# A change to a kernel

A Trainium2 kernel in Tile for eight cores. Each change is traced through the code before it is run; then its result is given, and at the end why.

## The inputs

From the reference program:

~~~python
kernel_name = 'mk_seq_postln_d1_jaxref_r4_80aa3b'
~~~

The reference program's inputs, by name, type and shape, before any split over the cores:

~~~text
L0_attn_x: bfloat16 [8, 512, 256]
L0_attn_ln1_w: bfloat16 [256]
L0_attn_ln1_b: bfloat16 [256]
L0_attn_Wqk: bfloat16 [64, 256]
L0_attn_bqk: bfloat16 [64]
L0_attn_Wv: bfloat16 [512, 256]
L0_attn_bv: bfloat16 [512]
L0_attn_Wg: bfloat16 [512, 256]
L0_attn_bg: bfloat16 [512]
L0_attn_Wo: bfloat16 [256, 512]
L0_attn_bo: bfloat16 [256]
L0_attn_ln2_w: bfloat16 [256]
L0_attn_ln2_b: bfloat16 [256]
L0_attn_gamma: bfloat16 [4, 64]
L0_attn_beta: bfloat16 [4, 64]
L0_attn_pos_emb: bfloat16 [65]
L0_ffn_Wfc_s: bfloat16 [256, 1024]
L0_ffn_bfc_s: bfloat16 [1024]
L0_ffn_Wproj_s: bfloat16 [1024, 256]
L0_ffn_bproj_s: bfloat16 [256]
L0_ffn_Wr: bfloat16 [256, 8]
L0_ffn_Wfc: bfloat16 [8, 256, 1024]
L0_ffn_bfc: bfloat16 [8, 1024]
L0_ffn_Wproj: bfloat16 [8, 1024, 256]
L0_ffn_bproj: bfloat16 [8, 256]
~~~

## The kernel

This version passes the check below.

~~~python
import contextlib
import numpy as np
import ml_dtypes
import concourse.bass as bass
from concourse import mybir
AF = mybir.ActivationFunctionType
OP = mybir.AluOpType
BF = mybir.dt.bfloat16
F32 = mybir.dt.float32
F16 = mybir.dt.float16
U32 = mybir.dt.uint32
I32 = mybir.dt.int32
E = mybir.EngineType
def input_shard_spec():
    return {"L0_attn_x": (("core_a", "core_b", "hbm"), None, None)}
def _consts():
    P = 128
    r = np.arange(P)
    ident = np.eye(P, dtype=np.float32)
    swap = np.where(r < 64, r, 64 + (r - 64 + 32) % 64)
    perm = np.zeros((P, P), np.float32)
    perm[swap, r] = 1.0
    ff = (r[:, None] % 64 == r[None, :] % 64).astype(np.float32)
    flip = np.zeros((P, P), np.float32)
    flip[r, (r // 64) * 64 + 63 - r % 64] = 1.0
    ones = np.ones((P, P), np.float32)
    ut = (r[:, None] < r[None, :]).astype(np.float32)
    half = 32
    pos = np.arange(512, dtype=np.float32)
    inv = (np.float32(10000.0) ** (-np.arange(half, dtype=np.float32) / np.float32(half))).astype(np.float32)
    sinu = pos[:, None] * inv[None, :]
    sin, cos = np.sin(sinu).T, np.cos(sinu).T
    cs = np.concatenate([cos, cos, -sin, sin], 0)
    a = np.concatenate([ident, perm], 1).astype(ml_dtypes.bfloat16)
    cen = np.eye(256, dtype=np.float32) - np.float32(1 / 256)
    cen = np.concatenate([cen[:P], cen[P:]], 1)
    b = np.concatenate([ff, flip, cs, ones, ut, cen], 1).astype(ml_dtypes.bfloat16)
    iota2 = np.broadcast_to(np.arange(1024)[None], (P, 1024))
    iotat = np.broadcast_to(np.arange(512)[None], (P, 512))
    aux = np.zeros((P, 4, 4))
    aux[:, :, 0] = r[:, None] + 128 * np.arange(4)[None]
    h = np.concatenate([iota2, iotat, aux.reshape(P, 16)], 1).astype(np.float16)
    iota8 = np.broadcast_to(np.arange(8)[None], (P, 8))
    slotid = r[:, None] + 128 * np.arange(8)[None]
    f = np.concatenate([iota8, slotid], 1).astype(np.float32)
    return a, b, h, f
def kernel(tc, ins, outs):
    nc = tc.nc
    out = outs[0]
    I = {k.replace("L0_attn_", "").replace("L0_ffn_", "f_"): v for k, v in ins.items()}
    cd = [nc.inline_tensor(v, name=f"k_consts{i}") for i, v in enumerate(_consts())]
    rdram = nc.dram_tensor("k_rel", [1, 128], BF)
    V, S, G, T = nc.vector, nc.scalar, nc.gpsimd, nc.tensor
    def row2(ap):
        return ap.rearrange("(r c) -> r c", c=128)
    with (
        tc.sbuf_pool(name="w", bufs=1) as wp,
        tc.sbuf_pool(name="sb", bufs=2) as sb,
        tc.psum_pool(name="ps", bufs=1) as ps,
        contextlib.ExitStack() as es,
    ):
        def W(shape, dt, name):
            return wp.tile(shape, dt, name=name)
        def mm(shape=(128, 512), dt=F32):
            return ps.tile(list(shape), dt, name="mm", tag="mm", bufs=4)
        def tp(shape=(128, 1024), dt=BF):
            return ps.tile(list(shape), dt, name="tp", tag="tp", bufs=2)
        es.enter_context(tc.manual_schedule())
        vecA = W([32, 128], BF, "vecA")
        V.memset(vecA[:], 0.0)
        wu = W([128, 512], BF, "wu")
        V.memset(wu[:], 0.0)
        brow = W([1, 1024], BF, "brow")
        neghalf = W([128, 4], F32, "neghalf")
        G.memset(neghalf[:], -0.5)
        q, q2 = nc.sync, nc.scalar
        x = W([128, 4, 256], BF, "x")
        ca = W([128, 256], BF, "ca")
        pe = W([1, 65], BF, "pe")
        wqk = W([128, 256], BF, "wqk")
        wv = W([128, 4, 256], BF, "wv")
        wg = W([128, 4, 256], BF, "wg")
        wo = W([128, 2, 512], BF, "wo")
        w2 = W([128, 256], BF, "w2")
        cb = W([128, 1536], BF, "cb")
        xs = I["x"][0].rearrange("(c p) d -> p c d", p=128)
        q.dma_start(out=x[:, 0:2, :], in_=xs[:, 0:2, :])
        q2.dma_start(out=ca[:], in_=cd[0][:, :])
        q.dma_start(out=x[:, 2:4, :], in_=xs[:, 2:4, :])
        q.dma_start(out=wqk[:], in_=bass.AP(tensor=I["Wqk"], offset=0, ap=[[0, 2], [256, 64], [1, 256]]))
        q2.dma_start(out=vecA[9:11], in_=row2(I["ln1_w"]))
        q2.dma_start(out=vecA[11:13], in_=row2(I["ln1_b"]))
        q2.dma_start(out=vecA[0:1, 0:64], in_=I["bqk"][None, :])
        q.dma_start(out=vecA[1:5, 0:64], in_=I["gamma"][:, :])
        q.dma_start(out=vecA[5:9, 0:64], in_=I["beta"][:, :])
        q.dma_start(out=wv[:], in_=I["Wv"].rearrange("(c p) d -> p c d", p=128))
        q.dma_start(out=vecA[13:17], in_=row2(I["bg"]))
        q.dma_start(out=vecA[17:19], in_=row2(I["bo"]))
        S.preload_act_table_set("silu_and_others")
        ident, perm = ca[:, 0:128], ca[:, 128:256]
        q.dma_start(out=wg[:], in_=I["Wg"].rearrange("(c p) d -> p c d", p=128))
        q.dma_start(out=cb[:], in_=cd[1][:, :])
        q.dma_start(out=pe[:], in_=I["pos_emb"][None, :])
        q.dma_start(out=w2[:], in_=I["ln2_w"][None, :].to_broadcast([128, 256]))
        q.dma_start(out=brow[0:1, 0:512], in_=I["bv"][None, :])
        q.dma_start(out=wo[:], in_=I["Wo"].rearrange("(c p) d -> p c d", p=128))
        ff, flip, cs = cb[:, 0:128], cb[:, 128:256], cb[:, 256:768]
        ones, ut, cen = cb[:, 768:896], cb[:, 896:1024], cb[:, 1024:1536].rearrange("p (k d) -> p k d", k=2)
        b2 = W([128, 256], BF, "b2")
        q.dma_start(out=b2[:], in_=I["ln2_b"][None, :].to_broadcast([128, 256]))
        rel = W([1, 128], BF, "rel")
        G.tensor_copy(rel[:], pe[:, 32:33].to_broadcast([1, 128]))
        G.tensor_copy(rel[:, 63:96], pe[:, 0:33])
        G.tensor_copy(rel[:, 31:63], pe[:, 32:0:-1])
        q.dma_start(out=rdram[0:1, 0:128], in_=rel[:, 0:128])
        vecB = W([88, 128], BF, "vecB")
        q.dma_start(out=vecB[64:72], in_=row2(I["f_bfc_s"]))
        q.dma_start(out=vecB[0:64], in_=I["f_bfc"].rearrange("e (r c) -> (e r) c", c=128))
        q.dma_start(out=vecB[72:88], in_=I["f_bproj"].rearrange("e (r c) -> (e r) c", c=128))
        hank = W([128, 64], BF, "hank")
        q.dma_start(out=hank[:], in_=bass.AP(tensor=rdram, offset=0, ap=[[0, 2], [1, 64], [1, 64]]))
        q.dma_start(out=brow[0:1, 768:1024], in_=I["f_bproj_s"][None, :])
        wr = W([128, 2, 8], BF, "wr")
        q.dma_start(out=wr[:], in_=I["f_Wr"].rearrange("(c p) e -> p c e", p=128))
        ch = W([128, 1552], F16, "ch")
        cf = W([128, 16], F32, "cf")
        iota, iotat, aux = ch[:, 0:1024], ch[:, 1024:1536], ch[:, 1536:1552].rearrange("p (c a) -> p c a", c=4)
        iota8, slotid = cf[:, 0:8], cf[:, 8:16]
        wfc, wpj = [], []
        srcs = [(I["f_Wfc_s"], I["f_Wproj_s"])] + [(I["f_Wfc"][e], I["f_Wproj"][e]) for e in range(8)]
        for e in range(9):
            a = W([128, 2, 1024], BF, f"wfc{e}")
            q.dma_start(out=a[:], in_=srcs[e][0].rearrange("(c p) h -> p c h", p=128))
            if e == 0:
                q.dma_start(out=cf[:], in_=cd[3][:, :])
                q.dma_start(out=ch[:], in_=cd[2][:, :])
            b = W([128, 8, 256], BF, f"wpj{e}")
            q.dma_start(out=b[:], in_=srcs[e][1].rearrange("(c p) h -> p c h", p=128))
            wfc.append(a)
            wpj.append(b)
        big = W([128, 8, 1024], BF, "big")
        vg = W([128, 8, 512], BF, "vg")
        xga = W([128, 2, 1536], BF, "xga")
        yTa = W([128, 2, 1536], BF, "yTa")
        yte = [W([128, 2, 512], BF, f"yte{i}") for i in range(3)]
        def bn(c, src, st, mv):
            V.bn_stats(st[:, c, :], src)
            V.bn_aggr(mv[:, c, :], st[:, c, :])
        def rstd(mv, cs_):
            n = cs_.stop - cs_.start
            ve = sb.tile([128, n], F32, name="ve", bufs=4)
            V.tensor_scalar(ve[:], mv[:, cs_, 1], 1e-5, None, OP.add)
            rs = sb.tile([128, n], F32, name="rs", bufs=8)
            G.tensor_tensor(rs[:], ve[:], neghalf[:, 0:n], OP.pow)
            return rs
        def transp(dst, blocks, idn, eng):
            t = tp()
            for n, b in enumerate(blocks):
                T.transpose(t[:, 128 * n : 128 * n + 128], b, ident if idn is None else idn)
            eng(dst, t[:, : 128 * len(blocks)])
        def flat(t):
            return t[:].rearrange("p a b -> p (a b)")
        def warm(n, after=None):
            p = tp((128, 512), F32)
            if after is not None:
                T.matmul(p[0:2, 0:2], after, after, start=True, stop=True)
            for _ in range(n):
                T.matmul(p[:], wu[:, 0:128], wu[:], start=True, stop=True)
        warm(10)
        st = W([128, 4, 6], F32, "st1")
        mv = W([128, 4, 2], F32, "mv1")
        xn = W([128, 4, 256], BF, "xn")
        rss = []
        for h in range(2):
            for c in (2 * h, 2 * h + 1):
                bn(c, x[:, c, :], st, mv)
            rss.append(rstd(mv, slice(2 * h, 2 * h + 2)))
        wqkT = W([128, 2, 128], BF, "wqkT")
        transp(flat(wqkT), [wqk[:, 128 * k : 128 * k + 128] for k in range(2)], perm, S.copy)
        wvT = W([128, 2, 512], BF, "wvT")
        transp(flat(wvT), [wv[:, j, 128 * k : 128 * k + 128] for k in range(2) for j in range(4)], None, S.copy)
        for c in range(4):
            V.tensor_scalar(xn[:, c, :], x[:, c, :], mv[:, c, 0:1], rss[c // 2][:, c % 2 : c % 2 + 1], OP.subtract, OP.mult)
            if c == 1:
                V.tensor_copy(vecA[0:9, 64:96], vecA[0:9, 32:64])
                V.tensor_copy(vecA[0:9, 96:128], vecA[0:9, 0:32])
        cA = W([128, 32], F32, "cA")
        xT = W([128, 2, 512], BF, "xT")
        t = tp()
        T.transpose(t[:, 0:32], vecA[:], ident[0:32, 0:32])
        V.tensor_copy(cA[:], t[:, 0:32])
        for k in range(2):
            t = tp((128, 512))
            for c in range(4):
                T.transpose(t[:, 128 * c : 128 * c + 128], xn[:, c, 128 * k : 128 * k + 128], ident)
            if k == 0:
                V.tensor_scalar(xT[:, k, :], t[:], cA[:, 9 + k : 10 + k], cA[:, 11 + k : 12 + k], OP.mult, OP.add)
            else:
                S.activation(xT[:, k, :], t[:], AF.Identity, scale=cA[:, 9 + k : 10 + k], bias=cA[:, 11 + k : 12 + k])
        im = W([128, 2, 512], BF, "im")
        G.tensor_copy(im[:, :, 0:256], cen)
        G.tensor_tensor(im[:, :, 256:512], cen, w2[:, None, :].to_broadcast([128, 2, 256]), OP.mult)
        bob = W([128, 2], BF, "bob")
        G.tensor_copy(bob[:], cA[:, 17:19])
        u_ps = mm()
        for k in range(2):
            T.matmul(u_ps[:], wqkT[:, k, :], xT[:, k, :], start=k == 0, stop=k == 1)
        u = W([128, 512], BF, "u")
        S.activation(u[:], u_ps[:], AF.Silu, bias=cA[:, 0:1])
        TT = {}
        def head(h):
            tt = W([128, 512], BF, f"T{h}")
            V.tensor_scalar(tt[:], u[:], cA[:, 1 + h : 2 + h], cA[:, 5 + h : 6 + h], OP.mult, OP.add)
            V.tensor_tensor(tt[:], tt[:], cs, OP.mult)
            TT[h] = tt
        v = vg[:, 0:4, :]
        gT = vg[:, 4:8, :]
        def val(c):
            p = mm()
            for k in range(2):
                T.matmul(p[:], xT[:, k, 128 * c : 128 * c + 128], wvT[:, k, :], start=k == 0, stop=False)
            T.matmul(p[:], ones[0:1, :], brow[:, 0:512], start=False, stop=True)
            S.activation(v[:, c, :], p[:], AF.Silu)
        wgT = W([128, 2, 512], BF, "wgT")
        def gate(j):
            p = mm()
            for k in range(2):
                T.matmul(p[:], wgT[:, k, 128 * j : 128 * j + 128], xT[:, k, :], start=k == 0, stop=k == 1)
            S.activation(gT[:, j, :], p[:], AF.Silu, bias=cA[:, 13 + j : 14 + j])
        transp(flat(wgT), [wg[:, j, 128 * k : 128 * k + 128] for k in range(2) for j in range(4)], None, V.tensor_copy)
        head(2)
        val(0)
        val(1)
        head(0)
        kf = W([128, 512], BF, "kf")
        kfp = mm()
        T.matmul(kfp[:], ff, TT[2][:], start=True, stop=True)
        val(2)
        S.copy(kf[:], kfp[:])
        head(3)
        val(3)
        bias = W([128, 128], F32, "bias")
        V.memset(bias[:], -1e30)
        bp = tp((128, 64), F32)
        T.matmul(bp[:], flip, hank[:], start=True, stop=True)
        V.tensor_copy(bias[0:64, 0:64], bp[0:64])
        V.tensor_copy(bias[64:128, 64:128], bp[64:128])
        p = mm()
        for c in range(4):
            s_ = slice(128 * c, 128 * c + 128)
            T.matmul(p[:, s_], kf[:, s_], TT[0][:, s_], start=True, stop=True)
        z = W([128, 4, 128], F32, "z")
        V.scalar_tensor_tensor(z[:], p[:].rearrange("p (a b) -> p a b", a=4), 1.0 / 64, bias[:, None, :].to_broadcast([128, 4, 128]), OP.mult, OP.add)
        at = W([128, 4, 128], BF, "at")
        V.scalar_tensor_tensor(at[:], z[:], 0.0, z[:], OP.max, OP.mult)
        lk = W([128, 4, 128], BF, "lk")
        p = mm()
        for c in range(4):
            s_ = slice(128 * c, 128 * c + 128)
            T.matmul(p[:, s_], TT[3][:, s_], ff, start=True, stop=True)
        S.copy(flat(lk), p[:])
        gate(0)
        kvp = mm()
        for c in range(4):
            T.matmul(kvp[:], lk[:, c, :], v[:, c, :], start=c == 0, stop=c == 3)
        kv = W([128, 512], BF, "kv")
        S.mul(kv[:], kvp[:], 1.0 / 512)
        head(1)
        woT = W([128, 4, 512], BF, "woT")
        def wot(j):
            p = tp((128, 512), F32)
            for k in range(2):
                T.matmul(p[:], wo[:, k, 128 * j : 128 * j + 128], im[:, k, :], start=k == 0, stop=k == 1)
            S.copy(woT[:, j, :], p[:])
        for j in range(1, 4):
            gate(j)
        wot(0)
        wot(1)
        S.preload_act_table_set("gelu_apprx_tanh_and_others")
        gd = W([128, 4, 512], BF, "gd")
        for j in range(4):
            p = mm()
            T.matmul(p[:], kv[:, 128 * j : 128 * j + 128], TT[1][:], start=True, stop=False)
            for c in range(4):
                T.matmul(p[:, 128 * c : 128 * c + 128], v[:, c, 128 * j : 128 * j + 128], at[:, c, :], start=False, stop=c == 3)
            V.tensor_tensor(gd[:, j, :], p[:], gT[:, j, :], OP.mult)
            if j < 2:
                wot(2 + j)
        p = tp((1, 512), F32)
        for k in range(2):
            T.matmul(p[:], bob[:, k : k + 1], im[:, k, :], start=k == 0, stop=k == 1)
        brow2 = W([1, 512], BF, "brow2")
        S.copy(brow2[:], p[:])
        cB = W([128, 88], F32, "cB")
        t = tp()
        T.transpose(t[:, 0:88], vecB[:], ident[0:88, 0:88])
        S.copy(cB[:], t[:, 0:88])
        xb = W([128, 4, 256], F32, "xb")
        G.tensor_tensor(xb[:], x[:], b2[:, None, :].to_broadcast([128, 4, 256]), OP.add)
        x2 = wv
        x2T = wvT
        y1 = W([128, 4, 256], F32, "y1")
        sq = W([128, 256], F32, "sq")
        st2, mv2 = W([128, 4, 6], F32, "st2"), W([128, 4, 2], F32, "mv2")
        st3, mv3 = W([128, 4, 6], F32, "st3"), W([128, 4, 2], F32, "mv3")
        rsq, rs3, aos = [None] * 2, [None] * 2, [None] * 4
        def outproj(c):
            ao = aos[c] = mm()
            for j in range(4):
                T.matmul(ao[:], gd[:, j, 128 * c : 128 * c + 128], woT[:, j, :], start=j == 0, stop=False)
            T.matmul(ao[:], ones[0:1, :], brow2[:], start=False, stop=True)
            if c % 2:
                S.activation(sq[:], ao[:, 0:256], AF.Square, scale=1.0 / 16, accum_out=mv2[:, c, 1:2])
            else:
                bn(c, ao[:, 0:256], st2, mv2)
        def resid(c):
            V.scalar_tensor_tensor(y1[:, c, :], aos[c][:, 256:512], rsq[c // 2][:, c % 2 : c % 2 + 1], xb[:, c, :], OP.mult, OP.add)
        def norm(c):
            V.tensor_scalar(x2[:, c, :], y1[:, c, :], mv3[:, c, 0:1], rs3[c // 2][:, c % 2 : c % 2 + 1], OP.subtract, OP.mult)
        def x2t(h):
            t = tp((128, 2, 256))
            for i in range(2):
                for k in range(2):
                    T.transpose(t[:, k, 128 * i : 128 * i + 128], x2[:, 2 * h + i, 128 * k : 128 * k + 128], ident)
            S.copy(x2T[:, :, 256 * h : 256 * h + 256], t[:])
        outproj(0)
        outproj(1)
        rsq[0] = rstd(mv2, slice(0, 2))
        outproj(2)
        outproj(3)
        resid(0)
        resid(1)
        rsq[1] = rstd(mv2, slice(2, 4))
        warm(6)
        bn(0, y1[:, 0, :], st3, mv3)
        bn(1, y1[:, 1, :], st3, mv3)
        rs3[0] = rstd(mv3, slice(0, 2))
        resid(2)
        resid(3)
        warm(4, rsq[1][:])
        bn(2, y1[:, 2, :], st3, mv3)
        norm(0)
        norm(1)
        warm(3, rs3[0][:])
        x2t(0)
        bn(3, y1[:, 3, :], st3, mv3)
        rs3[1] = rstd(mv3, slice(2, 4))
        norm(2)
        norm(3)
        warm(4)
        x2t(1)
        lg = tp((128, 4, 8), F32)
        for c in range(4):
            for k in range(2):
                T.matmul(lg[:, c, :], x2T[:, k, 128 * c : 128 * c + 128], wr[:, k, :], start=k == 0, stop=k == 1)
        hs = big[:, 0:4, :].rearrange("p a (b f) -> p (a b) f", f=512)
        def shared_fc(j):
            p = mm()
            for k in range(2):
                T.matmul(p[:], wfc[0][:, k, 128 * j : 128 * j + 128], x2T[:, k, :], start=k == 0, stop=k == 1)
            S.activation(hs[:, j, :], p[:], AF.Gelu_apprx_tanh, bias=cB[:, 64 + j : 65 + j])
        for j in range(5):
            shared_fc(j)
        mx = W([128, 4, 8], F32, "mx")
        mi = W([128, 4, 8], U32, "mi")
        for c in range(4):
            V.max(mx[:, c, :], lg[:, c, :])
        for c in range(4):
            V.max_index(mi[:, c, :], mx[:, c, :], lg[:, c, :])
        ef = W([128, 4, 2], F32, "ef")
        V.tensor_copy(ef[:], mi[:, :, 0:2])
        i8 = iota8[:, None, None, :].to_broadcast([128, 4, 2, 8])
        eb = ef[:, :, :, None].to_broadcast([128, 4, 2, 8])
        mk = W([128, 2, 4, 2, 8], BF, "mk")
        V.tensor_tensor(mk[:, 0], i8, eb, OP.is_equal)
        V.tensor_tensor(mk[:, 1], i8, eb, OP.is_gt)
        sel = W([128, 2, 4, 8], BF, "sel")
        mkf = mk[:].rearrange("p t c i e -> p (t c) i e")
        V.tensor_tensor(sel[:].rearrange("p t c e -> p (t c) e"), mkf[:, :, 0, :], mkf[:, :, 1, :], OP.add)
        d = W([128, 4], F32, "d")
        V.tensor_tensor(d[:], mx[:, :, 0], mx[:, :, 1], OP.subtract)
        th = W([128, 4], F32, "th")
        S.activation(th[:], d[:], AF.Tanh, scale=0.5)
        rk = tp((128, 6, 8), F32)
        for c in range(4):
            for c2 in range(4):
                T.matmul(rk[:, c, :], ones, sel[:, 1, c2, :], start=c2 == 0, stop=False)
            for c2 in range(c):
                T.matmul(rk[:, c, :], ones, sel[:, 0, c2, :], start=False, stop=False)
            T.matmul(rk[:, c, :], ut, sel[:, 0, c, :], start=False, stop=True)
        for c in range(4):
            T.matmul(rk[:, 4:6, :], ones, sel[:, :, c, :], start=c == 0, stop=c == 3)
        tmp = W([128, 4, 2, 8], F32, "tmp")
        V.tensor_tensor(tmp[:], mk[:, 0], rk[:, 0:4, None, :].to_broadcast([128, 4, 2, 8]), OP.mult)
        sl = W([128, 4, 2], F32, "sl")
        V.tensor_reduce(sl[:], tmp[:], axis=mybir.AxisListType.X, op=OP.add)
        ssum, sdif = W([128, 4], F32, "ssum"), W([128, 4], F32, "sdif")
        V.tensor_tensor(ssum[:], sl[:, :, 0], sl[:, :, 1], OP.add)
        G.tensor_copy(aux[:, :, 1], sl[:, :, 0])
        G.tensor_copy(aux[:, :, 2], th[:])
        G.tensor_scalar(aux[:, :, 3], th[:], -0.5, 0.5, OP.mult, OP.add)
        Pm = big[:, 4:8, :].bitcast(F16)
        pa = [sb.tile([128, 1024], F16, name="pa", bufs=3) for _ in range(3)]
        shared_fc(5)
        shared_fc(6)
        shared_fc(7)
        for c in (2, 3):
            S.activation(pa[c - 1][:], iota, AF.Abs, bias=ssum[:, c : c + 1], scale=-2.0)
        for c in range(2):
            V.tensor_scalar(pa[0][:], iota, sl[:, c, 0:1], None, OP.is_equal)
            V.tensor_scalar(Pm[:, c, :], iota, sl[:, c, 1:2], None, OP.is_equal)
            V.tensor_tensor(Pm[:, c, :], Pm[:, c, :], pa[0][:], OP.add)
            if c == 0:
                V.tensor_tensor(sdif[:], sl[:, :, 0], sl[:, :, 1], OP.subtract)
                V.scalar_tensor_tensor(sdif[:], sdif[:], -1.0, sdif[:], OP.mult, OP.max)
                cnt = W([1, 16], I32, "cnt")
                V.tensor_scalar(cnt[:, 0:8], rk[0:1, 4, :], 1.0, None, OP.max)
                V.tensor_copy(cnt[:, 8:16], rk[0:1, 5, :])
        for c in (2, 3):
            V.tensor_scalar(Pm[:, c, :], pa[c - 1][:], sdif[:, c : c + 1], None, OP.is_equal)
        G.memset(xga[:, :, 1024:1536], 0.0)
        for t in yte:
            G.memset(t[:], 0.0)
        acc = ps.tile([128, 4, 256], F32, name="acc", bufs=1)
        for h in range(2):
            T.matmul(acc[:, 2 * h : 2 * h + 2, :], ones[0:1, :], brow[:, None, 768:1024].to_broadcast([1, 2, 256]), start=True, stop=False, skip_group_check=True)
        def shared_proj(c):
            for k in range(2):
                yield T.matmul(acc[:, c, 128 * k : 128 * k + 128], x2T[:, k, 128 * c : 128 * c + 128], ident, start=False, stop=False, skip_group_check=True)
            for j in range(8):
                yield T.matmul(acc[:, c, :], hs[:, j, 128 * c : 128 * c + 128], wpj[0][:, j, :], start=False, stop=False, skip_group_check=True)
        for c in range(2):
            for _ in shared_proj(c):
                pass
        filler = (m for c in (2, 3) for m in shared_proj(c))
        gp = [[mm() for k in range(2)] for s in range(2)]
        for c in range(4):
            for s in range(2):
                for k in range(2):
                    T.matmul(gp[s][k][:], x2[:, c, 128 * k : 128 * k + 128], Pm[:, c, 512 * s : 512 * s + 512], start=c == 0, stop=c == 3)
        for s in range(2):
            for k in range(2):
                (S.copy if k else V.tensor_copy)(xga[:, k, 512 * s : 512 * s + 512], gp[s][k][:])
        ax_ps = tp((128, 8, 4), F32)
        for b in range(8):
            for c in range(4):
                T.matmul(ax_ps[:, b, :], Pm[:, c, 128 * b : 128 * b + 128], aux[:, c, :], start=c == 0, stop=c == 3)
        ax = W([128, 8, 4], F32, "ax")
        why = "counts of at most 512 tokens, clamped to at least 1 on the device"
        vals = []
        for h in range(2):
            _, vv = nc.values_load_multi_w_load_instructions(cnt[0:1, 4 * h : 4 * h + 4], engines=(E.PE, E.Activation, E.DVE), min_val=1, max_val=512, skip_runtime_bounds_check_because=why)
            vals += list(vv)
        why = "sums of the counts of at most 1024 pairs"
        offs = []
        for h in range(2):
            _, vv = nc.values_load_multi_w_load_instructions(cnt[0:1, 8 + 4 * h : 12 + 4 * h], engines=(E.DVE,), min_val=0, max_val=1024, skip_runtime_bounds_check_because=why)
            offs += list(vv)
        for e in range(8):
            for eng in (T, S, V):
                eng.move_shape([eng.shape_register(e)], [[(1, vals[e])]])
        tc.no_sync_barrier()
        xge, hTs, pp = [None] * 8, [None] * 8, [None] * 8
        def fetch(e):
            if e == 0:
                xge[e] = xga
                return
            t = sb.tile([128, 2, 512], BF, name="xge", bufs=3)
            V.tensor_copy(t[:], xga[:, :, bass.ds(offs[e], 512)])
            xge[e] = t
        def fc(e, j):
            pr, ar = T.shape_register(e), S.shape_register(e)
            if j == 0:
                hTs[e] = sb.tile([128, 8, 512], BF, name="hT")
            p = mm()
            for k in range(2):
                T.matmul(p[:].shape_from_register(pr), wfc[1 + e][:, k, 128 * j : 128 * j + 128], xge[e][:, k, 0:512].shape_from_register(pr), start=k == 0, stop=k == 1)
            S.activation(hTs[e][:, j, :].shape_from_register(ar), p[:].shape_from_register(ar), AF.Gelu_apprx_tanh, bias=cB[:, 8 * e + j : 8 * e + j + 1])
        def proj(e, j):
            pr = T.shape_register(e)
            if j == 0:
                pp[e] = [tp((128, 512), F32) for k in range(2)]
            for k in range(2):
                T.matmul(pp[e][k][:].shape_from_register(pr), wpj[1 + e][:, j, 128 * k : 128 * k + 128], hTs[e][:, j, :].shape_from_register(pr), start=j == 0, stop=j == 7)
        def collect(e):
            dr = V.shape_register(e)
            dst = yTa if e == 0 else yte[e % 3]
            for k in range(2):
                V.tensor_scalar(dst[:, k, 0:512].shape_from_register(dr), pp[e][k][:].shape_from_register(dr), cB[:, 72 + 2 * e + k : 73 + 2 * e + k], None, OP.add)
            if e > 0:
                V.tensor_copy(yTa[:, :, bass.ds(offs[e], 512)], dst[:])
        fetch(0)
        fetch(1)
        V.tensor_copy(ax[:], ax_ps[:])
        gt = W([128, 8], F32, "gt")
        V.tensor_tensor(gt[:], ax[:, :, 1], slotid, OP.is_equal)
        V.tensor_tensor(gt[:], gt[:], ax[:, :, 2], OP.mult)
        V.tensor_tensor(gt[:], gt[:], ax[:, :, 3], OP.add)
        Gm = vg
        fetch(2)
        for j in range(8):
            fc(0, j)
            for _ in range(2):
                next(filler, None)
        for e in range(8):
            for j in range(8):
                if e < 7:
                    fc(e + 1, j)
                proj(e, j)
                if e == 0:
                    next(filler, None)
            if e + 3 < 8:
                fetch(e + 3)
            G.tensor_scalar(Gm[:, e, :], iotat, ax[:, e, 0:1], gt[:, e : e + 1], OP.is_equal, OP.mult)
            collect(e)
        y = gd[:].rearrange("p a (b d) -> p (a b) d", d=256)
        for b in range(4):
            t = mm((128, 512), BF)
            for i in range(2):
                for k in range(2):
                    s_ = 256 * b + 128 * i
                    T.transpose(t[:, 256 * i + 128 * k : 256 * i + 128 * k + 128], yTa[:, k, s_ : s_ + 128], ident)
            (S.copy if b % 2 else V.tensor_copy)(y[:, 2 * b : 2 * b + 2, :].rearrange("p a b -> p (a b)"), t[:])
        mine = wg
        st4, mv4 = W([128, 4, 6], F32, "st4"), W([128, 4, 2], F32, "mv4")
        for h in range(2):
            for c in (2 * h, 2 * h + 1):
                for b in range(8):
                    T.matmul(acc[:, c, :], Gm[:, b, 128 * c : 128 * c + 128], y[:, b, :], start=False, stop=b == 7, skip_group_check=True)
            for c in (2 * h, 2 * h + 1):
                bn(c, acc[:, c, :], st4, mv4)
            rs = rstd(mv4, slice(2 * h, 2 * h + 2))
            for i in range(2):
                c = 2 * h + i
                V.tensor_scalar(mine[:, c, :], acc[:, c, :], mv4[:, c, 0:1], rs[:, i : i + 1], OP.subtract, OP.mult)
        es.close()
        every = big
        with tc.collective(replica_groups=[list(range(8))], shared_outs=[every[:]], sems=1) as cc:
            (recv,) = cc.sems
            cc.remote_dma_broadcast_einops(every[:], mine[:].rearrange("p a b -> p (a b)"), remote_sem=recv, repeat="R p f -> S p R f")
            cc.wait_inc(recv, 16, acquire=[every[:]])
        for r in range(8):
            (nc.sync if r % 2 else nc.scalar).dma_start(out=out[r].rearrange("(c p) d -> p c d", p=128), in_=every[:, r, :].rearrange("p (c d) -> p c d", c=4))
~~~

## The check

Each version is built for the chip and then run in the instruction-level simulator with its race detector on. The run must end, and the outputs must be finite and agree with the reference within bounds. A version can fail by a data race, a semaphore race, a deadlock, NaN or inf, wrong values, a read of memory that it has not written, or a refusal by the build. The simulator fills memory that was never written with NaN and refuses most reads of bytes that still belong to an earlier tile. Tile gives a tile its slot at its first write; tiles of one tag take their slots in the order in which the code first writes them, while other ready work may be reordered; a deadlock over slots is found when the kernel is built.

## Change 1, to the kernel above

~~~diff
--- before.py
+++ after.py
@@ -31,10 +31,13 @@
     sinu = pos[:, None] * inv[None, :]
     sin, cos = np.sin(sinu).T, np.cos(sinu).T
     cs = np.concatenate([cos, cos, -sin, sin], 0)
-    a = np.concatenate([ident, perm], 1).astype(ml_dtypes.bfloat16)
+    one0 = np.zeros((P, P), np.float32)
+    one0[0] = 1.0
     cen = np.eye(256, dtype=np.float32) - np.float32(1 / 256)
     cen = np.concatenate([cen[:P], cen[P:]], 1)
-    b = np.concatenate([ff, flip, cs, ones, ut, cen], 1).astype(ml_dtypes.bfloat16)
+    a = np.concatenate([ident, perm], 1).astype(ml_dtypes.bfloat16)
+    cen = cen.astype(ml_dtypes.bfloat16)
+    b = np.concatenate([ff, flip, cs, ones, ut, one0], 1).astype(ml_dtypes.bfloat16)
     iota2 = np.broadcast_to(np.arange(1024)[None], (P, 1024))
     iotat = np.broadcast_to(np.arange(512)[None], (P, 512))
     aux = np.zeros((P, 4, 4))
@@ -43,7 +46,7 @@
     iota8 = np.broadcast_to(np.arange(8)[None], (P, 8))
     slotid = r[:, None] + 128 * np.arange(8)[None]
     f = np.concatenate([iota8, slotid], 1).astype(np.float32)
-    return a, b, h, f
+    return a, b, h, f, cen
 def kernel(tc, ins, outs):
     nc = tc.nc
     out = outs[0]
@@ -70,10 +73,11 @@
         V.memset(vecA[:], 0.0)
         wu = W([128, 512], BF, "wu")
         V.memset(wu[:], 0.0)
-        brow = W([1, 1024], BF, "brow")
         neghalf = W([128, 4], F32, "neghalf")
         G.memset(neghalf[:], -0.5)
-        q, q2 = nc.sync, nc.scalar
+        brow = W([128, 1280], BF, "brow")
+        G.memset(brow[:], 0.0)
+        q, q2, q3 = nc.sync, nc.scalar, nc.sync
         x = W([128, 4, 256], BF, "x")
         ca = W([128, 256], BF, "ca")
         pe = W([1, 65], BF, "pe")
@@ -82,62 +86,46 @@
         wg = W([128, 4, 256], BF, "wg")
         wo = W([128, 2, 512], BF, "wo")
         w2 = W([128, 256], BF, "w2")
-        cb = W([128, 1536], BF, "cb")
+        cen = W([128, 2, 256], BF, "cen")
+        cb = W([128, 1152], BF, "cb")
         xs = I["x"][0].rearrange("(c p) d -> p c d", p=128)
         q.dma_start(out=x[:, 0:2, :], in_=xs[:, 0:2, :])
         q2.dma_start(out=ca[:], in_=cd[0][:, :])
         q.dma_start(out=x[:, 2:4, :], in_=xs[:, 2:4, :])
-        q.dma_start(out=wqk[:], in_=bass.AP(tensor=I["Wqk"], offset=0, ap=[[0, 2], [256, 64], [1, 256]]))
         q2.dma_start(out=vecA[9:11], in_=row2(I["ln1_w"]))
         q2.dma_start(out=vecA[11:13], in_=row2(I["ln1_b"]))
+        q.dma_start(out=wqk[:], in_=bass.AP(tensor=I["Wqk"], offset=0, ap=[[0, 2], [256, 64], [1, 256]]))
         q2.dma_start(out=vecA[0:1, 0:64], in_=I["bqk"][None, :])
         q.dma_start(out=vecA[1:5, 0:64], in_=I["gamma"][:, :])
         q.dma_start(out=vecA[5:9, 0:64], in_=I["beta"][:, :])
-        q.dma_start(out=wv[:], in_=I["Wv"].rearrange("(c p) d -> p c d", p=128))
+        q.dma_start(out=vecA[17:19], in_=row2(I["bo"]))
         q.dma_start(out=vecA[13:17], in_=row2(I["bg"]))
-        q.dma_start(out=vecA[17:19], in_=row2(I["bo"]))
         S.preload_act_table_set("silu_and_others")
         ident, perm = ca[:, 0:128], ca[:, 128:256]
+        q.dma_start(out=wv[:], in_=I["Wv"].rearrange("(c p) d -> p c d", p=128))
+        q.dma_start(out=wo[:], in_=I["Wo"].rearrange("(c p) d -> p c d", p=128))
+        q.dma_start(out=cen[:].rearrange("p k d -> p (k d)"), in_=cd[4][:, :])
+        q.dma_start(out=w2[:], in_=I["ln2_w"][None, :].to_broadcast([128, 256]))
         q.dma_start(out=wg[:], in_=I["Wg"].rearrange("(c p) d -> p c d", p=128))
         q.dma_start(out=cb[:], in_=cd[1][:, :])
+        q.dma_start(out=brow[0:1, 0:512], in_=I["bv"][None, :])
         q.dma_start(out=pe[:], in_=I["pos_emb"][None, :])
-        q.dma_start(out=w2[:], in_=I["ln2_w"][None, :].to_broadcast([128, 256]))
-        q.dma_start(out=brow[0:1, 0:512], in_=I["bv"][None, :])
-        q.dma_start(out=wo[:], in_=I["Wo"].rearrange("(c p) d -> p c d", p=128))
         ff, flip, cs = cb[:, 0:128], cb[:, 128:256], cb[:, 256:768]
-        ones, ut, cen = cb[:, 768:896], cb[:, 896:1024], cb[:, 1024:1536].rearrange("p (k d) -> p k d", k=2)
+        ones, ut, one0 = cb[:, 768:896], cb[:, 896:1024], cb[:, 1024:1152]
         b2 = W([128, 256], BF, "b2")
         q.dma_start(out=b2[:], in_=I["ln2_b"][None, :].to_broadcast([128, 256]))
         rel = W([1, 128], BF, "rel")
-        G.tensor_copy(rel[:], pe[:, 32:33].to_broadcast([1, 128]))
-        G.tensor_copy(rel[:, 63:96], pe[:, 0:33])
-        G.tensor_copy(rel[:, 31:63], pe[:, 32:0:-1])
-        q.dma_start(out=rdram[0:1, 0:128], in_=rel[:, 0:128])
         vecB = W([88, 128], BF, "vecB")
         q.dma_start(out=vecB[64:72], in_=row2(I["f_bfc_s"]))
         q.dma_start(out=vecB[0:64], in_=I["f_bfc"].rearrange("e (r c) -> (e r) c", c=128))
         q.dma_start(out=vecB[72:88], in_=I["f_bproj"].rearrange("e (r c) -> (e r) c", c=128))
-        hank = W([128, 64], BF, "hank")
-        q.dma_start(out=hank[:], in_=bass.AP(tensor=rdram, offset=0, ap=[[0, 2], [1, 64], [1, 64]]))
-        q.dma_start(out=brow[0:1, 768:1024], in_=I["f_bproj_s"][None, :])
+        q.dma_start(out=brow[0:1, 1024:1280], in_=I["f_bproj_s"][None, :])
         wr = W([128, 2, 8], BF, "wr")
         q.dma_start(out=wr[:], in_=I["f_Wr"].rearrange("(c p) e -> p c e", p=128))
         ch = W([128, 1552], F16, "ch")
         cf = W([128, 16], F32, "cf")
         iota, iotat, aux = ch[:, 0:1024], ch[:, 1024:1536], ch[:, 1536:1552].rearrange("p (c a) -> p c a", c=4)
         iota8, slotid = cf[:, 0:8], cf[:, 8:16]
-        wfc, wpj = [], []
-        srcs = [(I["f_Wfc_s"], I["f_Wproj_s"])] + [(I["f_Wfc"][e], I["f_Wproj"][e]) for e in range(8)]
-        for e in range(9):
-            a = W([128, 2, 1024], BF, f"wfc{e}")
-            q.dma_start(out=a[:], in_=srcs[e][0].rearrange("(c p) h -> p c h", p=128))
-            if e == 0:
-                q.dma_start(out=cf[:], in_=cd[3][:, :])
-                q.dma_start(out=ch[:], in_=cd[2][:, :])
-            b = W([128, 8, 256], BF, f"wpj{e}")
-            q.dma_start(out=b[:], in_=srcs[e][1].rearrange("(c p) h -> p c h", p=128))
-            wfc.append(a)
-            wpj.append(b)
         big = W([128, 8, 1024], BF, "big")
         vg = W([128, 8, 512], BF, "vg")
         xga = W([128, 2, 1536], BF, "xga")
@@ -166,7 +154,7 @@
                 T.matmul(p[0:2, 0:2], after, after, start=True, stop=True)
             for _ in range(n):
                 T.matmul(p[:], wu[:, 0:128], wu[:], start=True, stop=True)
-        warm(10)
+        warm(11)
         st = W([128, 4, 6], F32, "st1")
         mv = W([128, 4, 2], F32, "mv1")
         xn = W([128, 4, 256], BF, "xn")
@@ -175,38 +163,60 @@
             for c in (2 * h, 2 * h + 1):
                 bn(c, x[:, c, :], st, mv)
             rss.append(rstd(mv, slice(2 * h, 2 * h + 2)))
+        G.tensor_copy(rel[:], pe[:, 32:33].to_broadcast([1, 128]))
+        G.tensor_copy(rel[:, 63:96], pe[:, 0:33])
+        G.tensor_copy(rel[:, 31:63], pe[:, 32:0:-1])
+        hank = W([128, 64], BF, "hank")
+        wfc, wpj = [], []
+        srcs = [(I["f_Wfc_s"], I["f_Wproj_s"])] + [(I["f_Wfc"][e], I["f_Wproj"][e]) for e in range(8)]
+        for e in range(9):
+            a = W([128, 2, 1024], BF, f"wfc{e}")
+            if e == 0:
+                q.dma_start(out=rdram[0:1, 0:128], in_=rel[:, 0:128])
+            q.dma_start(out=a[:], in_=srcs[e][0].rearrange("(c p) h -> p c h", p=128))
+            if e == 0:
+                q.dma_start(out=hank[:], in_=bass.AP(tensor=rdram, offset=0, ap=[[0, 2], [1, 64], [1, 64]]))
+                q.dma_start(out=cf[:], in_=cd[3][:, :])
+                q.dma_start(out=ch[:], in_=cd[2][:, :])
+            b = W([128, 8, 256], BF, f"wpj{e}")
+            q.dma_start(out=b[:], in_=srcs[e][1].rearrange("(c p) h -> p c h", p=128))
+            wfc.append(a)
+            wpj.append(b)
         wqkT = W([128, 2, 128], BF, "wqkT")
         transp(flat(wqkT), [wqk[:, 128 * k : 128 * k + 128] for k in range(2)], perm, S.copy)
-        wvT = W([128, 2, 512], BF, "wvT")
-        transp(flat(wvT), [wv[:, j, 128 * k : 128 * k + 128] for k in range(2) for j in range(4)], None, S.copy)
         for c in range(4):
             V.tensor_scalar(xn[:, c, :], x[:, c, :], mv[:, c, 0:1], rss[c // 2][:, c % 2 : c % 2 + 1], OP.subtract, OP.mult)
-            if c == 1:
-                V.tensor_copy(vecA[0:9, 64:96], vecA[0:9, 32:64])
-                V.tensor_copy(vecA[0:9, 96:128], vecA[0:9, 0:32])
+        V.tensor_copy(vecA[0:9, 64:96], vecA[0:9, 32:64])
+        V.tensor_copy(vecA[0:9, 96:128], vecA[0:9, 0:32])
         cA = W([128, 32], F32, "cA")
         xT = W([128, 2, 512], BF, "xT")
+        xtp = [mm((128, 512), BF) for k in range(2)]
+        for c in range(4):
+            for k in range(2):
+                T.transpose(xtp[k][:, 128 * c : 128 * c + 128], xn[:, c, 128 * k : 128 * k + 128], ident)
         t = tp()
         T.transpose(t[:, 0:32], vecA[:], ident[0:32, 0:32])
         V.tensor_copy(cA[:], t[:, 0:32])
         for k in range(2):
-            t = tp((128, 512))
-            for c in range(4):
-                T.transpose(t[:, 128 * c : 128 * c + 128], xn[:, c, 128 * k : 128 * k + 128], ident)
-            if k == 0:
-                V.tensor_scalar(xT[:, k, :], t[:], cA[:, 9 + k : 10 + k], cA[:, 11 + k : 12 + k], OP.mult, OP.add)
-            else:
-                S.activation(xT[:, k, :], t[:], AF.Identity, scale=cA[:, 9 + k : 10 + k], bias=cA[:, 11 + k : 12 + k])
-        im = W([128, 2, 512], BF, "im")
-        G.tensor_copy(im[:, :, 0:256], cen)
-        G.tensor_tensor(im[:, :, 256:512], cen, w2[:, None, :].to_broadcast([128, 2, 256]), OP.mult)
-        bob = W([128, 2], BF, "bob")
-        G.tensor_copy(bob[:], cA[:, 17:19])
+            V.tensor_scalar(xT[:, k, :], xtp[k][:], cA[:, 9 + k : 10 + k], cA[:, 11 + k : 12 + k], OP.mult, OP.add)
+        wvT = W([128, 2, 512], BF, "wvT")
+        transp(flat(wvT), [wv[:, j, 128 * k : 128 * k + 128] for k in range(2) for j in range(4)], None, S.copy)
         u_ps = mm()
         for k in range(2):
             T.matmul(u_ps[:], wqkT[:, k, :], xT[:, k, :], start=k == 0, stop=k == 1)
         u = W([128, 512], BF, "u")
         S.activation(u[:], u_ps[:], AF.Silu, bias=cA[:, 0:1])
+        im = W([128, 2, 256], BF, "im")
+        V.tensor_tensor(im[:], cen[:], w2[:, None, :].to_broadcast([128, 2, 256]), OP.mult)
+        bob = W([128, 2], BF, "bob")
+        V.tensor_copy(bob[:], cA[:, 17:19])
+        woT = W([128, 4, 512], BF, "woT")
+        def wot(j, eng):
+            p = tp((128, 512), F32)
+            for i, m in enumerate((cen, im)):
+                for k in range(2):
+                    T.matmul(p[:, 256 * i : 256 * i + 256], wo[:, k, 128 * j : 128 * j + 128], m[:, k, :], start=k == 0, stop=k == 1)
+            eng(woT[:, j, :], p[:])
         TT = {}
         def head(h):
             tt = W([128, 512], BF, f"T{h}")
@@ -219,7 +229,7 @@
             p = mm()
             for k in range(2):
                 T.matmul(p[:], xT[:, k, 128 * c : 128 * c + 128], wvT[:, k, :], start=k == 0, stop=False)
-            T.matmul(p[:], ones[0:1, :], brow[:, 0:512], start=False, stop=True)
+            T.matmul(p[:], one0, brow[:, 0:512], start=False, stop=True)
             S.activation(v[:, c, :], p[:], AF.Silu)
         wgT = W([128, 2, 512], BF, "wgT")
         def gate(j):
@@ -227,17 +237,18 @@
             for k in range(2):
                 T.matmul(p[:], wgT[:, k, 128 * j : 128 * j + 128], xT[:, k, :], start=k == 0, stop=k == 1)
             S.activation(gT[:, j, :], p[:], AF.Silu, bias=cA[:, 13 + j : 14 + j])
-        transp(flat(wgT), [wg[:, j, 128 * k : 128 * k + 128] for k in range(2) for j in range(4)], None, V.tensor_copy)
+        wot(0, V.tensor_copy)
+        val(0)
         head(2)
-        val(0)
         val(1)
         head(0)
         kf = W([128, 512], BF, "kf")
         kfp = mm()
         T.matmul(kfp[:], ff, TT[2][:], start=True, stop=True)
+        S.copy(kf[:], kfp[:])
         val(2)
-        S.copy(kf[:], kfp[:])
         head(3)
+        transp(flat(wgT), [wg[:, j, 128 * k : 128 * k + 128] for k in range(2) for j in range(4)], None, V.tensor_copy)
         val(3)
         bias = W([128, 128], F32, "bias")
         V.memset(bias[:], -1e30)
@@ -266,17 +277,8 @@
         kv = W([128, 512], BF, "kv")
         S.mul(kv[:], kvp[:], 1.0 / 512)
         head(1)
-        woT = W([128, 4, 512], BF, "woT")
-        def wot(j):
-            p = tp((128, 512), F32)
-            for k in range(2):
-                T.matmul(p[:], wo[:, k, 128 * j : 128 * j + 128], im[:, k, :], start=k == 0, stop=k == 1)
-            S.copy(woT[:, j, :], p[:])
         for j in range(1, 4):
             gate(j)
-        wot(0)
-        wot(1)
-        S.preload_act_table_set("gelu_apprx_tanh_and_others")
         gd = W([128, 4, 512], BF, "gd")
         for j in range(4):
             p = mm()
@@ -284,17 +286,18 @@
             for c in range(4):
                 T.matmul(p[:, 128 * c : 128 * c + 128], v[:, c, 128 * j : 128 * j + 128], at[:, c, :], start=False, stop=c == 3)
             V.tensor_tensor(gd[:, j, :], p[:], gT[:, j, :], OP.mult)
-            if j < 2:
-                wot(2 + j)
-        p = tp((1, 512), F32)
-        for k in range(2):
-            T.matmul(p[:], bob[:, k : k + 1], im[:, k, :], start=k == 0, stop=k == 1)
-        brow2 = W([1, 512], BF, "brow2")
-        S.copy(brow2[:], p[:])
+            if j < 3:
+                wot(1 + j, S.copy)
+        p = tp((128, 512), F32)
+        for i, m in enumerate((cen, im)):
+            for k in range(2):
+                T.matmul(p[0:1, 256 * i : 256 * i + 256], bob[:, k : k + 1], m[:, k, :], start=k == 0, stop=k == 1)
+        S.copy(brow[0:1, 512:1024], p[0:1, :])
         cB = W([128, 88], F32, "cB")
         t = tp()
         T.transpose(t[:, 0:88], vecB[:], ident[0:88, 0:88])
         S.copy(cB[:], t[:, 0:88])
+        S.preload_act_table_set("gelu_apprx_tanh_and_others")
         xb = W([128, 4, 256], F32, "xb")
         G.tensor_tensor(xb[:], x[:], b2[:, None, :].to_broadcast([128, 4, 256]), OP.add)
         x2 = wv
@@ -303,18 +306,22 @@
         sq = W([128, 256], F32, "sq")
         st2, mv2 = W([128, 4, 6], F32, "st2"), W([128, 4, 2], F32, "mv2")
         st3, mv3 = W([128, 4, 6], F32, "st3"), W([128, 4, 2], F32, "mv3")
-        rsq, rs3, aos = [None] * 2, [None] * 2, [None] * 4
-        def outproj(c):
-            ao = aos[c] = mm()
-            for j in range(4):
-                T.matmul(ao[:], gd[:, j, 128 * c : 128 * c + 128], woT[:, j, :], start=j == 0, stop=False)
-            T.matmul(ao[:], ones[0:1, :], brow2[:], start=False, stop=True)
-            if c % 2:
-                S.activation(sq[:], ao[:, 0:256], AF.Square, scale=1.0 / 16, accum_out=mv2[:, c, 1:2])
-            else:
-                bn(c, ao[:, 0:256], st2, mv2)
+        rsq, rs3 = [None] * 2, [None] * 2
+        aoc = [None] * 2
+        aow = [None] * 2
+        def outproj(h):
+            for i, dst in ((0, aoc), (1, aow)):
+                ao = dst[h] = mm((128, 2, 256))
+                for c in (2 * h, 2 * h + 1):
+                    T.matmul(ao[:, c % 2, :], one0, brow[:, 512 + 256 * i : 768 + 256 * i], start=True, stop=False)
+                    for j in range(4):
+                        T.matmul(ao[:, c % 2, :], gd[:, j, 128 * c : 128 * c + 128], woT[:, j, 256 * i : 256 * i + 256], start=False, stop=j == 3)
+            ao = aoc[h]
+            S.activation(sq[:], ao[:, 1, :], AF.Square, scale=1.0 / 16, accum_out=mv2[:, 2 * h + 1, 1:2])
+            bn(2 * h, ao[:, 0, :], st2, mv2)
+            rsq[h] = rstd(mv2, slice(2 * h, 2 * h + 2))
         def resid(c):
-            V.scalar_tensor_tensor(y1[:, c, :], aos[c][:, 256:512], rsq[c // 2][:, c % 2 : c % 2 + 1], xb[:, c, :], OP.mult, OP.add)
+            V.scalar_tensor_tensor(y1[:, c, :], aow[c // 2][:, c % 2, :], rsq[c // 2][:, c % 2 : c % 2 + 1], xb[:, c, :], OP.mult, OP.add)
         def norm(c):
             V.tensor_scalar(x2[:, c, :], y1[:, c, :], mv3[:, c, 0:1], rs3[c // 2][:, c % 2 : c % 2 + 1], OP.subtract, OP.mult)
         def x2t(h):
@@ -325,12 +332,8 @@
             S.copy(x2T[:, :, 256 * h : 256 * h + 256], t[:])
         outproj(0)
         outproj(1)
-        rsq[0] = rstd(mv2, slice(0, 2))
-        outproj(2)
-        outproj(3)
         resid(0)
         resid(1)
-        rsq[1] = rstd(mv2, slice(2, 4))
         warm(6)
         bn(0, y1[:, 0, :], st3, mv3)
         bn(1, y1[:, 1, :], st3, mv3)
@@ -347,7 +350,8 @@
         rs3[1] = rstd(mv3, slice(2, 4))
         norm(2)
         norm(3)
-        warm(4)
+        warm(5)
+        warm(2, rs3[1][:])
         x2t(1)
         lg = tp((128, 4, 8), F32)
         for c in range(4):
@@ -359,7 +363,7 @@
             for k in range(2):
                 T.matmul(p[:], wfc[0][:, k, 128 * j : 128 * j + 128], x2T[:, k, :], start=k == 0, stop=k == 1)
             S.activation(hs[:, j, :], p[:], AF.Gelu_apprx_tanh, bias=cB[:, 64 + j : 65 + j])
-        for j in range(5):
+        for j in range(3):
             shared_fc(j)
         mx = W([128, 4, 8], F32, "mx")
         mi = W([128, 4, 8], U32, "mi")
@@ -401,9 +405,8 @@
         G.tensor_scalar(aux[:, :, 3], th[:], -0.5, 0.5, OP.mult, OP.add)
         Pm = big[:, 4:8, :].bitcast(F16)
         pa = [sb.tile([128, 1024], F16, name="pa", bufs=3) for _ in range(3)]
-        shared_fc(5)
-        shared_fc(6)
-        shared_fc(7)
+        for j in range(3, 8):
+            shared_fc(j)
         for c in (2, 3):
             S.activation(pa[c - 1][:], iota, AF.Abs, bias=ssum[:, c : c + 1], scale=-2.0)
         for c in range(2):
@@ -421,31 +424,18 @@
         G.memset(xga[:, :, 1024:1536], 0.0)
         for t in yte:
             G.memset(t[:], 0.0)
-        acc = ps.tile([128, 4, 256], F32, name="acc", bufs=1)
+        acc = [ps.tile([128, 2, 256], F32, name=f"acc{h}", bufs=1) for h in range(2)]
         for h in range(2):
-            T.matmul(acc[:, 2 * h : 2 * h + 2, :], ones[0:1, :], brow[:, None, 768:1024].to_broadcast([1, 2, 256]), start=True, stop=False, skip_group_check=True)
+            T.matmul(acc[h][:], one0, brow[:, None, 1024:1280].to_broadcast([128, 2, 256]), start=True, stop=False, skip_group_check=True)
         def shared_proj(c):
             for k in range(2):
-                yield T.matmul(acc[:, c, 128 * k : 128 * k + 128], x2T[:, k, 128 * c : 128 * c + 128], ident, start=False, stop=False, skip_group_check=True)
+                yield T.matmul(acc[c // 2][:, c % 2, 128 * k : 128 * k + 128], x2T[:, k, 128 * c : 128 * c + 128], ident, start=False, stop=False, skip_group_check=True)
             for j in range(8):
-                yield T.matmul(acc[:, c, :], hs[:, j, 128 * c : 128 * c + 128], wpj[0][:, j, :], start=False, stop=False, skip_group_check=True)
+                yield T.matmul(acc[c // 2][:, c % 2, :], hs[:, j, 128 * c : 128 * c + 128], wpj[0][:, j, :], start=False, stop=False, skip_group_check=True)
         for c in range(2):
             for _ in shared_proj(c):
                 pass
         filler = (m for c in (2, 3) for m in shared_proj(c))
-        gp = [[mm() for k in range(2)] for s in range(2)]
-        for c in range(4):
-            for s in range(2):
-                for k in range(2):
-                    T.matmul(gp[s][k][:], x2[:, c, 128 * k : 128 * k + 128], Pm[:, c, 512 * s : 512 * s + 512], start=c == 0, stop=c == 3)
-        for s in range(2):
-            for k in range(2):
-                (S.copy if k else V.tensor_copy)(xga[:, k, 512 * s : 512 * s + 512], gp[s][k][:])
-        ax_ps = tp((128, 8, 4), F32)
-        for b in range(8):
-            for c in range(4):
-                T.matmul(ax_ps[:, b, :], Pm[:, c, 128 * b : 128 * b + 128], aux[:, c, :], start=c == 0, stop=c == 3)
-        ax = W([128, 8, 4], F32, "ax")
         why = "counts of at most 512 tokens, clamped to at least 1 on the device"
         vals = []
         for h in range(2):
@@ -460,6 +450,19 @@
             for eng in (T, S, V):
                 eng.move_shape([eng.shape_register(e)], [[(1, vals[e])]])
         tc.no_sync_barrier()
+        gp = [[mm() for k in range(2)] for s in range(2)]
+        for c in range(4):
+            for s in range(2):
+                for k in range(2):
+                    T.matmul(gp[s][k][:], x2[:, c, 128 * k : 128 * k + 128], Pm[:, c, 512 * s : 512 * s + 512], start=c == 0, stop=c == 3)
+        for s in range(2):
+            for k in range(2):
+                (S.copy if k else V.tensor_copy)(xga[:, k, 512 * s : 512 * s + 512], gp[s][k][:])
+        ax_ps = tp((128, 8, 4), F32)
+        for b in range(8):
+            for c in range(4):
+                T.matmul(ax_ps[:, b, :], Pm[:, c, 128 * b : 128 * b + 128], aux[:, c, :], start=c == 0, stop=c == 3)
+        ax = W([128, 8, 4], F32, "ax")
         xge, hTs, pp = [None] * 8, [None] * 8, [None] * 8
         def fetch(e):
             if e == 0:
@@ -503,10 +506,11 @@
             for _ in range(2):
                 next(filler, None)
         for e in range(8):
-            for j in range(8):
-                if e < 7:
+            for j in range(10):
+                if e < 7 and j < 8:
                     fc(e + 1, j)
-                proj(e, j)
+                if j > 1:
+                    proj(e, j - 2)
                 if e == 0:
                     next(filler, None)
             if e + 3 < 8:
@@ -526,13 +530,13 @@
         for h in range(2):
             for c in (2 * h, 2 * h + 1):
                 for b in range(8):
-                    T.matmul(acc[:, c, :], Gm[:, b, 128 * c : 128 * c + 128], y[:, b, :], start=False, stop=b == 7, skip_group_check=True)
+                    T.matmul(acc[c // 2][:, c % 2, :], Gm[:, b, 128 * c : 128 * c + 128], y[:, b, :], start=False, stop=b == 7, skip_group_check=True)
             for c in (2 * h, 2 * h + 1):
-                bn(c, acc[:, c, :], st4, mv4)
+                bn(c, acc[c // 2][:, c % 2, :], st4, mv4)
             rs = rstd(mv4, slice(2 * h, 2 * h + 2))
             for i in range(2):
                 c = 2 * h + i
-                V.tensor_scalar(mine[:, c, :], acc[:, c, :], mv4[:, c, 0:1], rs[:, i : i + 1], OP.subtract, OP.mult)
+                V.tensor_scalar(mine[:, c, :], acc[c // 2][:, c % 2, :], mv4[:, c, 0:1], rs[:, i : i + 1], OP.subtract, OP.mult)
         es.close()
         every = big
         with tc.collective(replica_groups=[list(range(8))], shared_outs=[every[:]], sems=1) as cc:
~~~

### Trace

1. Hunks, in order.
   - Constants: `cen` becomes its own array, `cd[4]`; `one0` takes its place in `b`.
   - Head of the kernel: `brow` grows to [128, 1280] with a GpSimd memset; new `cen` tile; `cb` shrinks to 1152 columns; `q3` is unused.
   - DMAs: reordered. The `rel` copies, the `rdram` write, the `hank` read and the expert weight loads move below the first `rstd`.
   - Warm-ups: `warm(11)`, later `warm(5)` and `warm(2, rs3[1][:])`.
   - Layer norm 1: transposes go to two `mm` tiles; both `xT` halves are made on VectorE; the `vecA` copies move after the loop.
   - `im` is halved, `wot` takes an engine and two column halves, and `bob` moves to VectorE.
   - `val`, `kf`, `wgT` and the Gelu preload are reordered; `brow2` becomes `brow[0:1, 512:1024]`.
   - `outproj(h)` covers two chunks over two `mm` banks.
   - `shared_fc` is split 3 + 5; `acc` becomes two tiles; register loads precede the gather; `proj` lags `fc` by two.

2. Constant widths. `b` is 128 + 128 + 512 + 128 + 128 + 128 = 1152, matching `cb`. `one0` is columns 1024:1152. `cen` is two [128, 256] halves side by side, 512 columns, matching the `p (k d)` view. `return a, b, h, f, cen` makes it `cd[4]`.

3. Does anything read unwritten `brow` bytes? `T.matmul(p[:], one0, brow[:, 0:512], ...)` now reads 128 partitions. `G.memset(brow[:], 0.0)` comes before every DMA into row 0, and Tile orders those writes. Row 0 of `one0` is all ones and the rest zero, so each output row is `brow[0]`. Slices: 0:512 is `bv`, 512:1024 the projected `bo`, 1024:1280 `f_bproj_s`. The readers use 0:512, then 512:768 and 768:1024, then 1024:1280. All agree.

4. SBUF. `brow` adds 512 bytes per partition and `cen` 1024; `cb` loses 768, `im` 1024 and `brow2` 1024. The sum falls.

5. Could the moved DMAs block the sync queue? The `rdram` write waits for `rel` on GpSimd, behind two `rstd` pow operations, which need VectorE statistics of `x`. Both `x` loads and `pe` are issued earlier on that queue, so nothing waits backwards. The `hank` read now follows the `wfc0` load. The Trainium skill's DMA page says one queue does not order a read after a write, so the order must come from Tile's dependency on `rdram`, a true read-after-write in program order. How the builder tracks this raw DRAM access pattern is not printed.

6. Layer norm 1. `xtp[0]` and `xtp[1]` are two `mm` banks, first written at c=0 with k=0 then k=1. Each is bf16, 1024 bytes, inside one bank. Transposes write 128 columns with unit step, and nothing accumulates. `cA` is copied before VectorE uses it as pointer scalars. TensorE order is `wqk`, `xn`, `vecA`, `wv`, `u_ps`; VectorE order is `xn`, `vecA` copies, `cA`, `xT`. No cycle. The `vecA` copies touch rows 0:9, whose DMAs come earlier in the program.

7. `wot`. Group i=0 fills columns 0:256 with k=0,1 and closes. Group i=1 then starts in the same bank, which clears written-bits but not data. The first half is finished, so nothing is lost. The read of `p` follows both. `im` and `bob` are written before use, with legal VectorE operands. For `bo`, only `p[0:1, :]` is written and only that row is copied.

8. Orders inside attention. `S.copy(kf[:], kfp[:])` follows its matmul. `wgT` is filled before `gate(0)`. `woT[:, 0]` is filled early, and 1 to 3 in the `gd` loop at j=0,1,2, before `outproj`. All Silu uses still precede the Gelu preload.

9. `outproj`. h=0 takes two `mm` tiles and h=1 two more, so four are live against `bufs=4`. Earlier `mm` tiles have their last readers at the `gd` multiplies, which precede. The next `mm` is in `shared_fc`, after `resid(3)`. No slot cycle. Inside a tile, c%2=0 runs bias plus four matmuls and closes, then c%2=1 starts: the finished half keeps its data. Columns 256i of `woT` match 512+256i of `brow`.

10. Bank conflict in `outproj`? `S.activation(sq[:], ao[:, 1, :], ...)` and `bn(2 * h, ao[:, 0, :], ...)` read one bank from ScalarE and VectorE. The Trainium skill's PSUM page counts even two concurrent reads from different engines as a collision. Tile, however, serialises any same-bank pair of two engines within one tensor, and both are accesses of the tile `ao`. The suspicion closes there. `mv2[:, 1, 1]` comes from ScalarE and `mv2[:, 0, :]` from VectorE; `rstd` reads only index 1 of each, both written.

11. Warm-ups. `warm(2, rs3[1][:])` follows the `rstd` that makes it. The `rs` tiles number eight in all, against `bufs=8`.

12. PSUM total: `mm` 4, `tp` 2, `acc0` and `acc1` one each, which is 8 banks. Each `acc[h]` is [128, 2, 256] fp32, one bank. Its start matmul covers all 512 columns with the broadcast bias; everything later uses `start=False`. Index `acc[c // 2][:, c % 2]` gives c=0,1 in the first and 2,3 in the second. The final `bn` and subtraction use the same indices.

13. The gather after the loads. `cnt` is written on VectorE in the c=0 trip, before the loads. TensorE waits there, but the matmuls that VectorE's path to `cnt` needs, such as those into `rk`, come before. The four `gp` tiles reuse `shared_fc` banks, whose Gelu readers precede. `ax_ps` takes a `tp` slot after `rk`, and its copy precedes `proj(0, 0)`.

14. The lagged `proj`. At e=0: j=0,1 run `fc(1, j)` and no `proj`; j=2 runs `fc(1, 2)` and `proj(0, 0)`; j=8,9 run `proj(0, 6)` and `proj(0, 7)`. A middle trip, e=3, does the same with `fc(4, j)`. At e=7 only `proj(7, 0..7)` remains. `start=j == 0` and `stop=j == 7` see the inner index. `hT` has two buffers: e and e+1 are live, and e+2 is first written after `proj(e, 7)`. `pp[e]` takes both `tp` slots after `collect(e - 1)`. Filler: 20 matmuls, offered 16 + 10 places, so all are issued before `y` is added.

15. Weighing. No step gives a failure. The riskiest new access is the ScalarE and VectorE pair on one `ao` bank, closed by both naming the tile from `ao = aoc[h]`, which Tile serialises. Second is the moved `rdram` write and `hank` read, still write before read in program order. The version is expected to pass.

Verdict before the run: it passes the check (chance of passing: 86 in 100).

### Result

The version passed the check.

## Why change 1 passed

A near version read memory that it had not written, or went out of bounds:

~~~text
concourse.bass_interp.WorkerFailure: Worker process crashed during simulation: 1 (exit code 1), 2 (exit code 1), 3 (exit code 1), 4 (exit code 1), 5 (exit code 1), 6 (exit code 1), 7 (exit code 1), 8 (exit code 1)
Worker 1 raised RuntimeError: Attempt to read data for sbuf tensor rel_145 (id: 21) accessed memory that's uninitialized
(The other workers' errors are in this exception's `raised`, and on stderr.)
~~~

From that version to this one:

~~~diff
--- before.py
+++ after.py
@@ -127,20 +127,4 @@
         iota, iotat, aux = ch[:, 0:1024], ch[:, 1024:1536], ch[:, 1536:1552].rearrange("p (c a) -> p c a", c=4)
         iota8, slotid = cf[:, 0:8], cf[:, 8:16]
-        hank = W([128, 64], BF, "hank")
-        wfc, wpj = [], []
-        srcs = [(I["f_Wfc_s"], I["f_Wproj_s"])] + [(I["f_Wfc"][e], I["f_Wproj"][e]) for e in range(8)]
-        for e in range(9):
-            a = W([128, 2, 1024], BF, f"wfc{e}")
-            if e == 0:
-                q.dma_start(out=rdram[0:1, 0:128], in_=rel[:, 0:128])
-            q.dma_start(out=a[:], in_=srcs[e][0].rearrange("(c p) h -> p c h", p=128))
-            if e == 0:
-                q.dma_start(out=hank[:], in_=bass.AP(tensor=rdram, offset=0, ap=[[0, 2], [1, 64], [1, 64]]))
-                q.dma_start(out=cf[:], in_=cd[3][:, :])
-                q.dma_start(out=ch[:], in_=cd[2][:, :])
-            b = W([128, 8, 256], BF, f"wpj{e}")
-            q.dma_start(out=b[:], in_=srcs[e][1].rearrange("(c p) h -> p c h", p=128))
-            wfc.append(a)
-            wpj.append(b)
         big = W([128, 8, 1024], BF, "big")
         vg = W([128, 8, 512], BF, "vg")
@@ -183,4 +167,20 @@
         G.tensor_copy(rel[:, 63:96], pe[:, 0:33])
         G.tensor_copy(rel[:, 31:63], pe[:, 32:0:-1])
+        hank = W([128, 64], BF, "hank")
+        wfc, wpj = [], []
+        srcs = [(I["f_Wfc_s"], I["f_Wproj_s"])] + [(I["f_Wfc"][e], I["f_Wproj"][e]) for e in range(8)]
+        for e in range(9):
+            a = W([128, 2, 1024], BF, f"wfc{e}")
+            if e == 0:
+                q.dma_start(out=rdram[0:1, 0:128], in_=rel[:, 0:128])
+            q.dma_start(out=a[:], in_=srcs[e][0].rearrange("(c p) h -> p c h", p=128))
+            if e == 0:
+                q.dma_start(out=hank[:], in_=bass.AP(tensor=rdram, offset=0, ap=[[0, 2], [1, 64], [1, 64]]))
+                q.dma_start(out=cf[:], in_=cd[3][:, :])
+                q.dma_start(out=ch[:], in_=cd[2][:, :])
+            b = W([128, 8, 256], BF, f"wpj{e}")
+            q.dma_start(out=b[:], in_=srcs[e][1].rearrange("(c p) h -> p c h", p=128))
+            wfc.append(a)
+            wpj.append(b)
         wqkT = W([128, 2, 128], BF, "wqkT")
         transp(flat(wqkT), [wqk[:, 128 * k : 128 * k + 128] for k in range(2)], perm, S.copy)
~~~

The place that could most easily have broken is the moved `rdram` write. This change takes the three `G.tensor_copy(rel...)` calls from the head of the kernel and puts them after the first `rstd` calls. `q.dma_start(out=rdram[0:1, 0:128], in_=rel[:, 0:128])` reads all 128 elements of `rel`, so it must be traced after those copies.

In this version it is: `G.tensor_copy(rel[:], pe[:, 32:33].to_broadcast([1, 128]))` fills the whole row, the next two overwrite columns 63:96 and 31:63, and the weight loop that holds the DMA follows.

The near version keeps that loop above the copies. The DMA is then traced with no earlier writer of `rel`, so Tile has no write to make it wait for; its dependencies follow the order of the code. The simulator stopped on "sbuf tensor rel_145", "uninitialized". The message names the tensor but not the reading instruction; it is this DMA, since every other access of `rel` in the printed code is a write.

The rule is from the code and the message: a tile must be written, in code order, before the line that reads it. The moved `hank` read likewise follows the `rdram` write in the code.

The trace in hindsight. The forecast was right. Step 5 covers the deciding place: it says the write "waits for `rel` on GpSimd", which holds because the copies now precede the DMA, though it looked mainly at blocking and never says what the opposite order would do. Step 15 ranked the ScalarE and VectorE reads of one `ao` bank first and this move second. Recounted: `cb` 1152 columns; 8 PSUM banks; filler 20 matmuls against 26 places; 8 `rs` tiles against `bufs=8`. Step 5 left Tile's tracking of the raw `rdram` access pattern open; the pass agrees with an ordered `hank` read in the simulator, and a chip was not run.

To carry over. When a change moves the copies that fill a tile and the DMA that reads it, check that in code order every copy still comes before that DMA; a read traced first gets no wait on the later write.
